# A change to a kernel

A Trainium2 kernel in Tile for eight cores. Each change is traced through the code before it is run; then its result is given, and at the end why.

## The inputs

From the reference program:

~~~python
kernel_name = 'mk_seq_preln_d1_jaxref_r8_647397'
~~~

The reference program's inputs, by name, type and shape, before any split over the cores:

~~~text
L0_attn_x: bfloat16 [1, 2048, 128]
L0_attn_W_in: bfloat16 [2564, 128]
L0_attn_dw_weight: bfloat16 [256, 4]
L0_attn_dw_bias: bfloat16 [256]
L0_attn_W_out: bfloat16 [128, 256]
L0_attn_skip: bfloat16 [256]
L0_attn_dt_bias: bfloat16 [4]
L0_attn_theta_raw: bfloat16 [4, 128]
L0_attn_k_raw: bfloat16 [4, 128]
L0_ffn_router_w: bfloat16 [128, 8]
L0_ffn_router_b: bfloat16 [8]
L0_ffn_sw1: bfloat16 [128, 256]
L0_ffn_sb1: bfloat16 [256]
L0_ffn_sw2: bfloat16 [256, 128]
L0_ffn_sb2: bfloat16 [128]
L0_ffn_rw1: bfloat16 [8, 128, 256]
L0_ffn_rb1: bfloat16 [8, 256]
L0_ffn_rw2: bfloat16 [8, 256, 128]
L0_ffn_rb2: bfloat16 [8, 128]
~~~

## The kernel

This version passes the check below. Parts that the changes do not touch are left out, as marked.

~~~python
import numpy as np
import ml_dtypes
import concourse.bass as bass
from concourse import mybir
BF = mybir.dt.bfloat16
H = mybir.dt.float16
F32 = mybir.dt.float32
AF = mybir.ActivationFunctionType
OP = mybir.AluOpType
HB = 0.2
DT_MIN, DT_MAX = 0.0001, 0.1
K_MAX = 0.5
LN_EPS = 1e-5
L2_EPS = 1e-8
NT = 16
NC = 32
NG = 4
def input_shard_spec():
    hd = ("core_a", "core_b")
    return {
        "L0_attn_dw_weight": (hd, None),
        "L0_attn_dw_bias": (hd,),
        "L0_attn_skip": (hd,),
        "L0_attn_dt_bias": (hd,),
        "L0_attn_theta_raw": (hd, "hbm"),
        "L0_attn_k_raw": (hd, "hbm"),
    }
def _consts():
    t = np.arange(128)
    c2, half, tau = t // 64, (t // 32) % 2, t % 32
# ... lines 31 to 47 left out
def kernel(tc, ins, outs):
    nc = tc.nc
    V, S, P, T = nc.vector, nc.scalar, nc.gpsimd, nc.tensor
# ... lines 51 to 57 left out
    with tc.sbuf_pool(name="sb", bufs=1) as sb, \
            tc.sbuf_pool(name="wk", bufs=2) as wk, \
            tc.tile_pool(name="pmm", bufs=3, space=bass.MemoryType.PSUM) as pmm, \
            tc.tile_pool(name="pe_", bufs=2, space=bass.MemoryType.PSUM) as pe_, \
            tc.tile_pool(name="pz", bufs=2, space=bass.MemoryType.PSUM) as pz, \
            tc.tile_pool(name="po", bufs=1, space=bass.MemoryType.PSUM) as po:
        def mm_tile(shape, dt=F32, nm="mm"):
            return pmm.tile(shape, dt, tag="mm", name=nm)
        def sc_tile(shape, dt=F32, nm="sc"):
            return pe_.tile(shape, dt, tag="e", name=nm)
        def z_tile(shape, dt=F32, nm="z"):
            return pz.tile(shape, dt, tag="z", name=nm)
        def o_tile(shape, dt=F32, nm="o"):
            return po.tile(shape, dt, tag="o", name=nm)
        def tsc(eng, o, a, s1, op0=OP.mult, s2=None, op1=None):
            if s2 is None:
                eng.tensor_scalar(out=o, in0=a, scalar1=s1, scalar2=None, op0=op0)
            else:
                eng.tensor_scalar(out=o, in0=a, scalar1=s1, scalar2=s2, op0=op0, op1=op1)
        def tt(eng, o, a, b, op=OP.mult):
            eng.tensor_tensor(out=o, in0=a, in1=b, op=op)
        def stt(eng, o, a, s, b, op0=OP.mult, op1=OP.add):
            eng.scalar_tensor_tensor(out=o, in0=a, scalar=s, in1=b, op0=op0, op1=op1)
        ms = tc.manual_schedule(engines={mybir.EngineType.PE, mybir.EngineType.Activation, mybir.EngineType.DVE, mybir.EngineType.Pool})
        ms.__enter__()
        W = g["W_in"]
        apid = nc.scalar.partition_id()
        ahead = apid // 2
        wdt = sb.tile([128, 1], BF, name="wdt")
        nc.scalar.dma_start(out=wdt[:], in_=W[bass.ds(512 + ahead, 1), :].rearrange("o d -> d o"))
        S.preload_act_table_set("natural_log_exp_and_others")
        cb = sb.tile([128, 128], BF, name="cb")
        nc.sync.dma_start(out=cb[:], in_=cb_d[:, :])
        idb = cb[:, :]
        xin = sb.tile([128, NT, 128], BF, name="xin")
# ... lines 93 to 95 left out
        tk = sb.tile([128, 2, 64], BF, name="tk")
        P.dma_start(out=tk[:, 0, :], in_=g["theta_raw"][0].partition_broadcast(128))
        P.dma_start(out=tk[:, 1, :], in_=g["k_raw"][0].partition_broadcast(128))
        cf = sb.tile([128, 256], F32, name="cf")
        nc.sync.dma_start(out=cf[:], in_=cf_d[:, :])
        dtb = sb.tile([128, 1], BF, name="dtb")
        nc.sync.dma_start(out=dtb[:], in_=g["dt_bias"][:].partition_broadcast(128))
        ch = sb.tile([128, 448], H, name="ch")
# ... lines 104 to 110 left out
        idh = ch[:, 0:128]
        cmask = ch[:, 128:256]
# ... lines 113 to 118 left out
        wxn = sb.tile([64, 128], BF, name="wxn")
        P.dma_start(out=wxn[:], in_=W[bass.ds(256 + head * 64, 64), :])
        wbc = sb.tile([128, 4, 128], BF, name="wbc")
        P.dma_start(out=wbc[:], in_=W[bass.ds(516 + head * 512, 512), :].rearrange("(g n) d -> n g d", n=128))
        dww = sb.tile([64, 4], BF, name="dww")
# ... lines 124 to 127 left out
        wn = sb.tile([64, 4, 128], BF, name="wn")
        for gi in range(4):
            nc.sync.dma_start(out=wn[:, gi, :], in_=W[bass.ds(516 + shead * 512 + snh * 64 + gi * 128, 64), :])
        dwb = sb.tile([1, 64], BF, name="dwb")
        nc.sync.dma_start(out=dwb[:], in_=g["dw_bias"][:].unsqueeze(0))
        skb = sb.tile([128, 64], BF, name="skb")
        nc.sync.dma_start(out=skb[:], in_=g["skip"][:].partition_broadcast(128))
        wzn = sb.tile([128, 2, 128], BF, name="wzn")
        nc.sync.dma_start(out=wzn[:], in_=W[0:256, :].rearrange("(k p) d -> p k d", p=128))
        won = sb.tile([128, 256], BF, name="won")
        nc.sync.dma_start(out=won[:], in_=g["W_out"][:, :])
        b1n = sb.tile([9, 256], BF, name="b1n")
        ones = sb.tile([128, 128], BF, name="ones")
        V.memset(ones[:], 1.0)
        ebase = sb.tile([128, 8], F32, name="ebase")
        V.memset(ebase[:], float(np.e))
        nhalf = sb.tile([128, 2], F32, name="nhalf")
        V.memset(nhalf[:], -0.5)
        XT = sb.tile([128, 4 + 2048], H, name="XT")
        V.memset(XT[:, 0:4], 0.0)
        U = sb.tile([128, NT, 2, 64], H, name="U")
        QTb = [sb.tile([128, 4, 3, 64], H, name=f"QTb{i}") for i in range(4)]
        E = sb.tile([64, 33, 33], F32, name="E")
        V.memset(E[:], 0.0)
        V.memset(E[:, :, 0:1], 1.0)
        FSf = [sb.tile([128, 8, 68], H, name=f"FSf{i}") for i in range(NG)]
        FSg = [sb.tile([128, 8, 68], H, name=f"FSg{i}") for i in range(NG)]
# ... lines 155 to 157 left out
        WT = sb.tile([128, 9, 128], H, name="WT")
        FG = sb.tile([128, 2, 33], F32, name="FG")
# ... lines 160 to 162 left out
        cc = sb.tile([128, 7], F32, name="cc")
        dt2 = sb.tile([128, 2, 4, NT], H, name="dt2")
        dsq = sb.tile([128, NT], F32, name="dsq")
        ek = sb.tile([128, 2, 64], F32, name="ek")
        akr = sb.tile([128, 64], F32, name="akr")
        akh = sb.tile([128, 64], H, name="akh")
        RR = sb.tile([128, NT, 64], H, name="RR")
        cps = z_tile([128, 8], F32, "cps")
        dps = z_tile([128, 16], F32, "dps")
        xr = sb.tile([128, 2048], BF, name="xr")
        def raw(q):
            tp = mm_tile([128, 4, 128], BF, "tr")
            for j in range(4):
                T.transpose(tp[:, j, :], xin[:, 4 * q + j, :], idb)
            S.copy(xr[:, 512 * q:512 * q + 512], tp[:].rearrange("p a b -> p (a b)"))
        def dtmm(q):
            for j in range(4):
                k = 4 * q + j
                T.matmul(dps[:, k:k + 1], xr[:, 128 * k:128 * k + 128], wdt[:], start=True, stop=True)
        st = sb.tile([128, NT, 6], F32, name="st")
        mean = sb.tile([128, NT], F32, name="mean")
        rstd = sb.tile([128, NT], F32, name="rstd")
        xn = sb.tile([128, NT, 128], H, name="xn")
        nsw = sb.tile([128, 2], F32, name="nsw")
        lna = sb.tile([128, NT], F32, name="lna")
        lnb = sb.tile([128, NT], F32, name="lnb")
        def lnstat(lo, hi):
            sl = slice(lo, hi)
            me, mo = st[:, sl, 1], st[:, sl, 4]
# ... lines 192 to 201 left out
        def xn_dve(k):
            tsc(V, xn[:, k, :], xin[:, k, :], mean[:, k:k + 1], OP.subtract, rstd[:, k:k + 1], OP.mult)
        def xt_T(q):
            tp = sc_tile([128, 4, 128], H, "tp")
            for j in range(4):
                T.transpose(tp[:, j, :], xn[:, 4 * q + j, :], idh)
            return tp
        def xt_copy(q, tp):
            S.copy(XT[:, 4 + 512 * q:516 + 512 * q], tp[:].rearrange("p a b -> p (a b)"))
        wnh = sb.tile([64, 4, 128], H, name="wnh")
        By, Bv, Cy, Cv = (wnh[:, i, :] for i in range(4))
        wxh = sb.tile([64, 128], H, name="wxh")
        dwf = sb.tile([64, 4], F32, name="dwf")
        DG = sb.tile([64, 10, 64], H, name="DG")
        dwbh = sb.tile([1, 64], BF, name="dwbh")
        skh = sb.tile([128, 64], F32, name="skh")
        PTs = sb.tile([128, NC, 2, 32], H, name="PTs")
        TTT = sb.tile([128, 2, 128], H, name="TTT")
# ... lines 220 to 222 left out
        P.tensor_copy(out=wxh[:], in_=wxn[:])
        P.tensor_copy(out=dwf[:], in_=dww[:])
        tt(P, DG[:, 5:9, :], id64.unsqueeze(1).to_broadcast([64, 4, 64]), dwf[:].unsqueeze(2).to_broadcast([64, 4, 64]))
        jk = o_tile([128, 512], F32, "jk")
        def keep_warm(n):
            for _ in range(n):
                T.matmul(jk[:, 0:256], idb, xr[:, 0:256], start=True, stop=True, skip_group_check=True)
# ... lines 230 to 248 left out
        nmr = sb.tile([128, 2], F32, name="nmr")
# ... lines 250 to 253 left out
        P.tensor_copy(out=wnh[:], in_=wn[:])
        P.tensor_copy(out=dwbh[:], in_=dwb[:])
        dt = sb.tile([128, NT], F32, name="dt")
        GR = sb.tile([128, 2, 128], H, name="GR")
# ... lines 258 to 280 left out
        P.tensor_copy(out=akh[:], in_=akr[:])
        tt(P, akh[64:128, :], akr[64:128, :], akh[64:128, :], OP.subtract)
        tt(P, RR[:], akh[:].unsqueeze(1).to_broadcast([128, NT, 64]), mk16.unsqueeze(2).to_broadcast([128, NT, 64]))
        dl = sb.tile([128, 2, NT, 2], F32, name="dl")
# ... lines 285 to 297 left out
        rho = sb.tile([64, 32], F32, name="rho")
        pf = sb.tile([64, 32], F32, name="pf")
        om = sb.tile([64, 32], F32, name="om")
        dth = sb.tile([128, NT], H, name="dth")
        V.tensor_copy(out=dth[:], in_=dt[:])
        tt(V, dsq[:], dt[:], dt[:])
        V.tensor_copy(out=dt2[:, 0, 0, :], in_=dt[:])
        xn_dve(5)
        V.tensor_copy(out=dt2[:, 0, 2, :], in_=dsq[:])
        tsc(V, om[:], dcp[:], -1.0 / HB, OP.mult, 1.0, OP.add)
        xn_dve(6)
        V.reciprocal(out=rho[:], in_=om[:])
        V.tensor_tensor_scan(out=pf[:], data0=om[:], data1=om[:], initial=1.0, op0=OP.mult, op1=OP.bypass)
        tsc(V, rho[:], rho[:], -1.0, OP.add)
        tS = sb.tile([128, 2, 2], F32, name="tS")
        tP = sb.tile([128, 2, 2, 16], F32, name="tP")
        def tables(eng):
            m = 1
            while m <= 16:
                eng.tensor_copy(out=tS[:, :, 0], in_=FG[:, :, m])
                tsc(eng, tS[:, 0, 1:2], FG[:, 1, m:m + 1], cnA)
                tsc(eng, tS[:, 1, 1:2], FG[:, 1, m:m + 1], cnk, OP.mult, FG[:, 0, m:m + 1], OP.add)
                tt(eng, tP[:, :, :, 0:m], FG[:, :, 1:m + 1].unsqueeze(1).to_broadcast([128, 2, 2, m]),
                   tS[:].unsqueeze(3).to_broadcast([128, 2, 2, m]))
                tt(eng, FG[:, :, m + 1:2 * m + 1], tP[:, :, 0, 0:m], tP[:, :, 1, 0:m], OP.add)
                m *= 2
# ... lines 324 to 336 left out
        WXT = sb.tile([128, 4, 64], H, name="WXT")
        XDT = sb.tile([128, 2048], H, name="XDT")
        u = sb.tile([128, NT, 64], H, name="u")
        nrm = sb.tile([128, 2, NT], F32, name="nrm")
        scu = sb.tile([128, NT], F32, name="scu")
        sku = sb.tile([128, NT, 64], F32, name="sku")
        LD2 = sb.tile([128, NT, 64], H, name="LD2")
        IVs = [sb.tile([128, 8, 2, 32], H, name=f"IV{i}") for i in range(NG)]
        WZT = sb.tile([128, 256], BF, name="WZT")
        WOT = sb.tile([128, 2, 128], BF, name="WOT")
        XTo = sb.tile([128, 256], H, name="XTo")
        sz = sb.tile([128, 2, 256], H, name="sz")
        b1T = sb.tile([128, 2, 9], F32, name="b1T")
        PP = sb.tile([64, 33, 33], H, name="PP")
        dtT = sb.tile([128, 128], H, name="dtT")
        nps = o_tile([128, 2, NT], F32, "nps")
        POOL_EN = (1, 3)
        ens, yps = {}, {}
        pairs = [(q, i) for q in range(4) for i in range(2)]
        def yp_mm(x):
            q, i = pairs[x]
            yp = (z_tile if x in (2, 7) else mm_tile)([128, 512], F32, "yp")
            T.matmul(yp[:], GR[:, i, :], XT[:, 4 + 512 * q:516 + 512 * q], start=True, stop=True)
            yps[x] = yp
            if x in POOL_EN:
                yc = wk.tile([128, 512], H, name="yc", bufs=3)
                S.copy(yc[:], yp[:])
                yps[x] = yc
        def en_mul(x, h=None):
            q, i = pairs[x]
            if not h:
                ens[x] = wk.tile([128, 512], H, name="en", bufs=8)
            en = ens[x]
            lo, hi = (0, 512) if h is None else (256 * h, 256 * h + 256)
            tt(P if x in POOL_EN else V, en[:, lo:hi], yps[x][:, lo:hi], XT[:, 4 + 512 * q + lo:4 + 512 * q + hi])
        def en_mm(x):
            q, i = pairs[x]
            for j in range(4):
                k = 4 * q + j
                T.matmul(nps[:, i, k:k + 1], ens[x][:, 128 * j:128 * j + 128], ones[:, 0:1], start=True, stop=True, skip_group_check=True)
        def ld(q):
            ldp = mm_tile([128, 4, 64], F32, "ldp")
            T.matmul(ldp[:], dtT[:], RR[:, 4 * q:4 * q + 4, :], start=True, stop=True)
            S.activation(LD2[:, 4 * q:4 * q + 4, :], ldp[:], AF.Ln, bias=1.0)
        def iv(gi):
            lp = sc_tile([128, 4, 128], F32, "lp")
            for j in range(4):
                k = 4 * gi + j
                for a in range(2):
                    T.matmul(lp[64 * a:64 * a + 64, j, :], LD2[:, k, :], trih, start=True, stop=True, skip_group_check=True)
            S.activation(IVs[gi][:].rearrange("p c a t -> p (c a t)"), lp[:].rearrange("p a b -> p (a b)"), AF.Exp, scale=-1.0)
        def weights(k0):
            ks = list(range(k0, min(k0 + 4, 9)))
            wp = sc_tile([128, 4, 128], F32, "wp")
            for k in ks:
                for h2 in range(2):
                    ts_ = terms[k][h2]
                    for n, (src, dg) in enumerate(ts_):
                        T.matmul(wp[:, k - k0, 64 * h2:64 * h2 + 64], src, dg, start=(n == 0), stop=(n == len(ts_) - 1), skip_group_check=True)
            S.copy(WT[:, k0:k0 + len(ks), :], wp[:, 0:len(ks), :])
        def xdt(q, eng):
            bc = (sc_tile if eng is P else mm_tile)([128, 4, 128], F32, "bc")
            for j in range(4):
                k = 4 * q + j
                T.matmul(bc[:, j, :], dth[:, k:k + 1].to_broadcast([128, 128]), idh, start=True, stop=True)
            src = bc
            if eng is P:
                src = wk.tile([128, 4, 128], H, name="bcs", bufs=3)
                S.copy(src[:], bc[:])
            def mul(lo=0, hi=512):
                tt(eng, XDT[:, 512 * q + lo:512 * q + hi], src[:].rearrange("p a b -> p (a b)")[:, lo:hi], XT[:, 4 + 512 * q + lo:4 + 512 * q + hi])
            return mul
        def conv(q, pieces=1):
            up = (mm_tile if q == 0 else sc_tile)([128, 8, 64], F32, "up")
            T.matmul(up[:], ones[0:1, 0:128], dwbh[:].unsqueeze(1).to_broadcast([1, 8, 64]), start=True, stop=False, skip_group_check=True)
            for k in range(8):
                tk0 = 4 + 128 * (8 * q + k)
                for j in range(4):
                    T.matmul(up[:, k, :], XT[:, tk0 - 3 + j:tk0 - 3 + j + 128], WXT[:, j, :], start=False, stop=(j == 3), skip_group_check=True)
                if pieces > 1 and (k + 1) % (8 // pieces) == 0:
                    yield
            S.activation(u[:, 8 * q:8 * q + 8, :], up[:], AF.Silu)
            yield
        def umul(eng, lo, hi):
            for c2 in range(2):
                ps = slice(64 * c2, 64 * c2 + 64)
                tt(eng, U[ps, lo:hi, c2, :], u[ps, lo:hi], scu[ps, lo:hi].unsqueeze(2).to_broadcast([64, hi - lo, 64]))
        def skmul(q):
            tt(P, sku[:, 8 * q:8 * q + 8], u[:, 8 * q:8 * q + 8], skh[:].unsqueeze(1).to_broadcast([128, 8, 64]))
        def inputs(gi):
            t0 = 512 * gi
            xs = XT[:, 4 + t0:516 + t0]
            xds = XDT[:, t0:t0 + 512]
            return xs, xds, *(v.rearrange("p (c a t) -> p c a t", c=8, a=2) for v in (xs, xds))
        def k_pa(gi):
            xs, xds, _, _ = inputs(gi)
            pa = mm_tile([128, 8, 2, 32], F32, "pa")
            paf = pa[:].rearrange("p c a t -> p (c a t)")
            T.matmul(paf, WT[:, 6, :], xds, start=True, stop=False)
            T.matmul(paf, WT[:, 0, :], xs, start=False, stop=True)
            return pa
        def k_pb(gi):
            _, _, xs4, xds4 = inputs(gi)
            pb = mm_tile([128, 8, 2, 32], F32, "pb")
            T.matmul(pb[:, :, 0, :], WT[:, 8, :], xds4[:, :, 0, :], start=True, stop=False, skip_group_check=True)
            T.matmul(pb[:, :, 1, :], WT[:, 7, :], xds4[:, :, 1, :], start=False, stop=False, skip_group_check=True)
            T.matmul(pb[:, :, 0, :], WT[:, 2, :], xs4[:, :, 0, :], start=False, stop=False, skip_group_check=True)
            T.matmul(pb[:, :, 1, :], WT[:, 1, :], xs4[:, :, 1, :], start=False, stop=True, skip_group_check=True)
            return pb
        def q_pa(gi):
            xs, _, _, _ = inputs(gi)
            pa = mm_tile([128, 8, 2, 32], F32, "pa")
            T.matmul(pa[:].rearrange("p c a t -> p (c a t)"), WT[:, 3, :], xs, start=True, stop=True)
            return pa
        def q_pb(gi):
            _, _, xs4, _ = inputs(gi)
            pb = mm_tile([128, 8, 2, 32], F32, "pb")
            T.matmul(pb[:, :, 0, :], WT[:, 4, :], xs4[:, :, 0, :], start=True, stop=False, skip_group_check=True)
            T.matmul(pb[:, :, 1, :], WT[:, 5, :], xs4[:, :, 1, :], start=False, stop=True, skip_group_check=True)
            return pb
        k0ab = []
        xown = sb.tile([128, 2, 128], BF, name="xown")
        w1 = sb.tile([128, 9, 256], BF, name="w1")
        w2 = sb.tile([128, 9, 2, 128], BF, name="w2")
        b2 = sb.tile([8, 128], BF, name="b2")
        b2s = sb.tile([1, 128], BF, name="b2s")
        rw = sb.tile([128, 8], BF, name="rw")
        rb = sb.tile([1, 8], BF, name="rb")
# ... lines 465 to 586 left out
        batches = {8: (1, 9), 16: (9, 17), 24: (17, 25), 28: (25, 29)}
        def scale(lo, hi):
            n = hi - lo
            tt(V, PP[:, lo:hi, :], E[:, lo:hi, :], pf[:, lo - 1:hi - 1].unsqueeze(2).to_broadcast([64, n, 33]))
        def emm(lo, hi):
            n = hi - lo
            ept = sc_tile([33, 8, 64], H, "ept")
            for i in range(lo, hi):
                T.transpose(ept[:, i - lo, :], PP[:, i, :], id64)
            S.copy(PTs[0:33, :, 1, lo - 1:hi - 1], ept[:, 0:n, 32:64].rearrange("p s c -> p c s"))
            S.copy(PTs[0:33, :, 0, 33 - hi:33 - lo].rearrange("p c s -> p s c")[:, ::-1, :], ept[:, 0:n, 0:32])
# ... lines 598 to 606 left out
        for _ in fl:
# ... lines 608 to 614 left out
        for _ in range(3):
            T.matmul(jk4[:, 0:256], idh, XT[:, 0:256], start=True, stop=True, skip_group_check=True)
        EP = sb.tile([33, 64], H, name="EP")
        epl = z_tile([33, 64], H, "epl")
        T.transpose(epl[:], PP[:, 32, :], id64)
        V.tensor_copy(out=EP[:], in_=epl[:])
        emm(29, 33)
        ep = z_tile([128, 2, 2, 32], F32, "ep")
        for fi in range(2):
            T.matmul(ep[:, fi, :, :].rearrange("p a c -> p (a c)"), TTT[0:33, fi, :], EP[:], start=True, stop=True, skip_group_check=True)
        ef = sb.tile([128, 2, 2, 32], F32, name="ef")
        V.tensor_copy(out=ef[:], in_=ep[:])
        f1, g1 = ef[:, 0, 1, 0:31], ef[:, 1, 1, 0:31]
        f2, g2 = ef[:, 0, 0, 1:32], ef[:, 1, 0, 1:32]
        t_ = sb.tile([128, 10, 31], F32, name="t_")
        Fp, Gp, m1, m2, m3, m4, de, rd, ro, rr = (t_[:, i, :] for i in range(10))
        SC = sb.tile([128, 31, 2], F32, name="SC")
        PSI = [sb.tile([128, 8, 2, 64], H, name=f"PSI{i}") for i in range(4)]
        def mkpsi(i, lo, hi, eng):
            n = hi - lo
            tt(eng, PSI[i][:, lo:hi], eeh.unsqueeze(1).unsqueeze(1).to_broadcast([128, n, 2, 64]),
               SC[:, 8 * i + lo:8 * i + hi, :].unsqueeze(3).to_broadcast([128, n, 2, 64]))
        def trans():
            tt(V, m2, g1, g2)
            tt(V, m1, f1, f2)
            tt(V, m3, f1, g2)
            tt(V, m4, g1, f2)
            stt(V, Fp, m2, cnA, m1)
            tt(V, m3, m3, m4, OP.add)
            stt(V, Gp, m2, cnk, m3)
            tt(V, m4, Fp, Fp)
            tsc(V, m1, Gp, cA)
            tsc(V, ro, Gp, cco)
            stt(V, m1, Fp, cnk, m1)
            stt(V, rd, Gp, ccd, Fp)
            tt(V, m1, m1, Gp)
            yield
            tt(V, de, m1, m4, OP.add)
            V.reciprocal(out=rr, in_=de)
            for lo, a, b in ((0, rd, ro), (64, ro, rd)):
                sl = slice(lo, lo + 64)
                tt(V, SC[sl, :, 0], a[sl], rr[sl])
                tt(V, SC[sl, :, 1], b[sl], rr[sl])
            mkpsi(0, 0, 4, P)
            mkpsi(0, 4, 8, P)
            yield
        O = sb.tile([128, NT, 64], H, name="O")
        KTs, QTs, KNs, STs = {}, {}, {}, {}
        def psi(c):
            return PSI[c // 8][:, c % 8, :, :].rearrange("p a b -> p (a b)")
        def field(gi, fi, tile_fn):
            fp = tile_fn([128, 8, 2, 32], F32, "fp")
            T.matmul(fp[:].rearrange("p c a t -> p (c a t)"), TTT[:, fi, :],
                     PTs[:, 8 * gi:8 * gi + 8, :, :].rearrange("p c a t -> p (c a t)"), start=True, stop=True)
            S.copy((FSf, FSg)[fi][gi][:].rearrange("p c (a t) -> p c a t", a=2)[:, :, :, 0:32], fp[:])
        def view(FS, off):
            return FS[:, :, 0:66].rearrange("p c (a t) -> p c a t", a=2)[:, :, :, off:off + 32]
        def prod1(gi, which, pa):
            p1 = wk.tile([128, 8, 2, 32], H, name="p1", bufs=6)
            tt(V, p1[:], pa[:], view(FSf[gi], which))
            return p1
        def prod2(gi, which, pb, p1, eng):
            if which == 0:
                KT = wk.tile([128, 8, 2, 32], H, name="KT", bufs=4)
                dst = KT[:].rearrange("p (j c) a t -> p j c (a t)", j=4)
                KTs[gi] = KT
            else:
                dst = QTb[gi][:, :, 0:3:2, :]
                QTs[gi] = QTb[gi]
            p2 = wk.tile([128, 8, 2, 32], H, name="p2", bufs=6)
            tt(V, p2[:], pb[:], view(FSg[gi], which))
            tt(eng, dst, p1[:].rearrange("p (j c) a t -> p j c (a t)", j=4), p2[:].rearrange("p (j c) a t -> p j c (a t)", j=4), OP.add)
        def ivmul(gi, which):
            iv_ = IVs[gi][:, :, which, :]
            if which == 0:
                dst = KTs[gi][:, :, 0, :]
            else:
                dst = QTs[gi][:, :, 0:3:2, 32:64]
                iv_ = iv_.rearrange("p (j c) t -> p j c t", j=4)
            tt(V, dst, dst, iv_)
        def kn(gi):
            KTf = KTs[gi][:].rearrange("p c a t -> p (c a t)")
            KN = wk.tile([128, 4, 128], H, name="KN", bufs=4)
            if gi == NG - 1:
                P.memset(KN[64:128, 3], 0.0)
            for lo, hi in ((0, 2), (2, 4)) if gi == 0 else ((0, 4),):
                kp = sc_tile([128, 4, 128], F32, "kp")
                for j in range(lo, hi):
                    for c2 in range(2):
                        c = 8 * gi + 2 * j + c2
                        if c < NC - 1:
                            T.matmul(kp[64 * c2:64 * c2 + 64, j, :], KTf[:, 128 * j + 64 * c2:128 * j + 64 * c2 + 64], psi(c), start=True, stop=True, skip_group_check=True)
                if hi < 4 or gi < NG - 1:
                    S.activation(KN[:, lo:hi], kp[:, lo:hi], AF.Copy, scale=1.0 / 16)
                else:
                    S.activation(KN[:, 0:3], kp[:, 0:3], AF.Copy, scale=1.0 / 16)
                    S.activation(KN[0:64, 3], kp[0:64, 3], AF.Copy, scale=1.0 / 16)
            KNs[gi] = KN
        def scores(gi):
            KTf = KTs[gi][:].rearrange("p c a t -> p (c a t)")
            sp = sc_tile([128, 4, 128], F32, "sp")
            for j in range(4):
                T.matmul(sp[:, j, :], KTf[:, 128 * j:128 * j + 128], QTs[gi][:, j, 0:3:2, :], start=True, stop=True)
            ST = wk.tile([128, 4, 128], H, name="ST", bufs=4)
            tt(V, ST[:], sp[:], cmask.unsqueeze(1).to_broadcast([128, 4, 128]))
            STs[gi] = ST
        zb = {}
        ops = {}
        def ostep(k):
            gi, j = k // 4, k % 4
            if gi not in ops:
                both = o_tile([128, 2, 4, 64], F32, "op_")
                ops[gi], ops[gi + 1] = both[:, 0], both[:, 1]
            op_ = ops[gi][:, j, :]
            for c2 in range(2):
                T.matmul(op_, STs[gi][:, j, :], U[:, k, c2, :], start=(c2 == 0), stop=False, skip_group_check=True)
            for c2 in range(2):
                if 2 * k + c2 > 0:
                    T.matmul(op_, QTs[gi][:, j, c2:c2 + 2, :].rearrange("p b t -> p (b t)"), zb[2 * k + c2][:], start=False, stop=(c2 == 1), skip_group_check=True)
# ... lines 734 to 737 left out
        field(0, 0, mm_tile)
        field(0, 1, sc_tile)
        xdt(1, P)()
        xdt(2, P)()
        next(conv(0))
        tr = trans()
        next(tr)
        p1 = prod1(0, 0, k0ab[0])
        next(tr)
        prod2(0, 0, k0ab[1], p1, V)
        ivmul(0, 0)
        umul(V, 0, 4)
        q0a = q_pa(0)
        q0b = q_pb(0)
        jk3 = o_tile([128, 512], F32, "jk3")
        for _ in range(2):
            T.matmul(jk3[:, 0:256], idh, XT[:, 0:256], start=True, stop=True, skip_group_check=True)
        kn(0)
        umul(P, 4, 8)
        p1 = prod1(0, 1, q0a)
        prod2(0, 1, q0b, p1, V)
        ivmul(0, 1)
        pt = {}
        cv = conv(1, 8)
        def field_mm(gi, fi):
            fp = mm_tile([128, 8, 2, 32], F32, "fp")
            T.matmul(fp[:].rearrange("p c a t -> p (c a t)"), TTT[:, fi, :],
                     PTs[:, 8 * gi:8 * gi + 8, :, :].rearrange("p c a t -> p (c a t)"), start=True, stop=True)
            pt["f", gi, fi] = fp
        def field_copy(gi, fi):
            S.copy((FSf, FSg)[fi][gi][:].rearrange("p c (a t) -> p c a t", a=2)[:, :, :, 0:32], pt["f", gi, fi][:])
        def sum_(gi, which):
            p1, p2 = pt["p", gi, which]
            if which == 0:
                KTs[gi] = wk.tile([128, 8, 2, 32], H, name="KT", bufs=4)
                dst = KTs[gi][:].rearrange("p (j c) a t -> p j c (a t)", j=4)
            else:
                QTs[gi] = QTb[gi]
                dst = QTs[gi][:, :, 0:3:2, :]
            tt(V, dst, *(p[:].rearrange("p (j c) a t -> p j c (a t)", j=4) for p in (p1, p2)), OP.add)
        def mul2(gi, which, pb):
            p2 = wk.tile([128, 8, 2, 32], H, name="p2", bufs=6)
            tt(V, p2[:], pb[:], view(FSg[gi], which))
            pt["p", gi, which] = pt["p1", gi, which], p2
        def mul1(gi, which, pa):
            pt["p1", gi, which] = prod1(gi, which, pa)
        def kn_mm(gi):
            KTf = KTs[gi][:].rearrange("p c a t -> p (c a t)")
            kp = pt["kp", gi] = sc_tile([128, 4, 128], F32, "kp")
            for j in range(4):
                for c2 in range(2):
                    c = 8 * gi + 2 * j + c2
                    if c < NC - 1:
                        T.matmul(kp[64 * c2:64 * c2 + 64, j, :], KTf[:, 128 * j + 64 * c2:128 * j + 64 * c2 + 64], psi(c), start=True, stop=True, skip_group_check=True)
        KN3 = wk.tile([128, 4, 128], H, name="KN", bufs=4)
        def kn_copy(gi):
            kp = pt["kp", gi]
            if gi < NG - 1:
                KN = wk.tile([128, 4, 128], H, name="KN", bufs=4)
                S.activation(KN[:], kp[:], AF.Copy, scale=1.0 / 16)
            else:
                KN = KN3
                S.activation(KN[:, 0:3], kp[:, 0:3], AF.Copy, scale=1.0 / 16)
                S.activation(KN[0:64, 3], kp[0:64, 3], AF.Copy, scale=1.0 / 16)
            KNs[gi] = KN
        def sp_mm(gi):
            KTf = KTs[gi][:].rearrange("p c a t -> p (c a t)")
            sp = pt["sp", gi] = sc_tile([128, 4, 128], F32, "sp")
            for j in range(4):
                T.matmul(sp[:, j, :], KTf[:, 128 * j:128 * j + 128], QTs[gi][:, j, 0:3:2, :], start=True, stop=True)
        def sp_mask(gi):
            ST = STs[gi] = wk.tile([128, 4, 128], H, name="ST", bufs=4)
            tt(V, ST[:], pt["sp", gi][:], cmask.unsqueeze(1).to_broadcast([128, 4, 128]))
        def z_mm(c):
            gi, k, c2 = c // 8, c // 2, c % 2
            zt_ = z_tile([128, 512], F32, "zps")
            zp = pt["z", c] = zt_[:, 0:64]
            T.matmul(zp, KNs[gi][:, k % 4, :], U[:, k, c2, :], start=True, stop=(c == 0), skip_group_check=True)
            if c > 0:
                n = 256 if c < 8 else 128
                T.matmul(zt_[:, 256:256 + n], idh, XT[:, 0:n], start=False, stop=False, skip_group_check=True)
                T.matmul(zp, psi(c), zb[c][:], start=False, stop=True, skip_group_check=True)
        def z_copy(c):
            zn = wk.tile([128, 64], H, tag="zb", bufs=31, name="zb")
            S.copy(zn[:], pt["z", c])
            zb[c + 1] = zn
        def o1(gi, lo, hi):
            tmp = pt["o", gi, lo] = wk.tile([128, 4, 64], F32, name="otmp", bufs=5)
            ks = slice(4 * gi + lo, 4 * gi + hi)
            tt(V, tmp[:, lo:hi], ops[gi][:, lo:hi], nrm[:, 1, ks].unsqueeze(2).to_broadcast([128, hi - lo, 64]))
        def o2(gi, lo, hi):
            ks = slice(4 * gi + lo, 4 * gi + hi)
            tt(V, O[:, ks, :], pt["o", gi, lo][:, lo:hi], sku[:, ks, :], OP.add)
        def bc_mm():
            bc = pt["bc"] = sc_tile([128, 4, 128], F32, "bc")
            for j in range(4):
                T.matmul(bc[:, j, :], dth[:, 12 + j:13 + j].to_broadcast([128, 128]), idh, start=True, stop=True)
        def bc_copy():
            pt["bcs"] = wk.tile([128, 4, 128], H, name="bcs", bufs=3)
            S.copy(pt["bcs"][:], pt["bc"][:])
        def x3():
            tt(P, XDT[:, 1536:2048], pt["bcs"][:].rearrange("p a b -> p (a b)"), XT[:, 4 + 1536:4 + 2048])
        def gate_T():
            zt = pt["zt"] = mm_tile([128, 4, 128], BF, "zt")
            for i in range(2):
                T.transpose(zt[:, i, :], wzn[:, i, :], idb)
                T.transpose(zt[:, 2 + i, :], won[:, 128 * i:128 * i + 128], idb)
        def gate_W():
            S.copy(WZT[:], pt["zt"][:, 0:2, :].rearrange("p a b -> p (a b)"))
            S.copy(WOT[:], pt["zt"][:, 2:4, :])
        def gate_mm():
            zgp = pt["zgp"] = mm_tile([128, 2, 256], F32, "zgp")
            for i in range(2):
                T.matmul(zgp[:, i, :], WZT[:, 128 * i:128 * i + 128], XTo[:], start=True, stop=True)
        def gate_act():
            S.activation(sz[:], pt["zgp"][:], AF.Silu)
        def bias_T():
            bp = pt["bp"] = mm_tile([128, 2, 10], BF, "bp")
            for i in range(2):
                T.transpose(bp[:, i, 0:9], b1n[:, 128 * i:128 * i + 128], idb[0:9, 0:9])
        def bias_copy():
            S.copy(b1T[:], pt["bp"][:, :, 0:9])
        def conv_mm(i):
            next(cv)
            next(cv)
        def keep(key, fn):
            def go(b):
                pt[key, b] = fn(b)
            return go
        steps = {
            "z": z_mm, "c": z_copy, "o": ostep,
# ... lines 869 to 871 left out
            "K": lambda b: mul1(b, 0, pt["ka", b]), "L": lambda b: mul2(b, 0, pt["kb", b]),
            "M": lambda b: sum_(b, 0), "N": lambda b: ivmul(b, 0),
            "Q": lambda b: mul1(b, 1, pt["qa", b]), "R": lambda b: mul2(b, 1, pt["qb", b]),
            "S": lambda b: sum_(b, 1), "T": lambda b: ivmul(b, 1),
            "kn": kn_mm, "KN": kn_copy, "sp": sp_mm, "ST": sp_mask,
# ... lines 877 to 879 left out
            "cv": conv_mm, "sk": skmul,
        }
        single = {
            "u": lambda: next(cv), "U8": lambda: umul(P, 8, 16), "bm": bc_mm, "bc": bc_copy, "X3": x3,
# ... lines 884 to 887 left out
        z0 c0 f1 h2 bm F1 Pb2 H2 z1 h1 km c1 ka1 z2 H1 K1 Pb1 c2 kb1 bc z3 Pa1 L1 M1 c3 sp0 Pb3 f2 z4 N1 c4 kb2 ST0 z5
        F2 ka2 c5 z6 kn1 c6 z7 cv0 K2 KN1 c7 z8 cv1 L2 M2 X3 c8 qa2 z9 Pa2 Q2 cv2 c9 qa1 z10 Q1 cv3 o0 c10 N2 sk0 z11
        qb2 u f3 c11 z12 c12 R2 S2 kn2 z13 c13 F3 qb1 z14 ka3 c14 R1 U8 z15 KN2 sk1 c15 h3 z16 S1 c16 H3 kb3 T2 z17 o2
        T1 K3 L3 c17 o1 z18 sp1 Pa3 c18 z19 c19 qa3 M3 z20 qb3 N3 c20 Q3 z21 c21 kn3 ST1 z22 c22 zt KN3 o3 z23 o7 c23
        o5 bp z24 R3 o6 o4 c24 z25 S3 bT A0 sp2 c25 z26 T3 c26 sp3 A1 z27 c27 z28 c28 B0 ST3 z29 B1 o12 ST2 o13 c29
        A30 z30 o8 c30 o14 o15 o10 o11 B30 A31 B31 o9 WO A2 zg sz B2
# ... lines 894 to 901 left out
        REC = sb.tile([128, 8, 2, 64], H, name="REC")
# ... lines 903 to 911 left out
        def keep_warm2(n):
            for _ in range(n):
                T.matmul(jk2[:], idh, XT[:, 0:512], start=True, stop=True, skip_group_check=True)
        keep_warm2(2)
        yT = sb.tile([128, 2, 256], H, name="yT")
# ... lines 917 to 924 left out
        x1 = sb.tile([128, 2, 128], F32, name="x1")
        st2 = sb.tile([128, 2, 6], F32, name="st2")
        mv = sb.tile([128, 2, 2], F32, name="mv")
        rs2 = sb.tile([128, 2], F32, name="rs2")
        xn2 = sb.tile([128, 2, 128], H, name="xn2")
        x2T = sb.tile([128, 256], H, name="x2T")
# ... lines 931 to 948 left out
        V.tensor_copy(out=x2T[:], in_=x2p[:].rearrange("p a b -> p (a b)"))
        h1 = sb.tile([128, 9, 2, 256], H, name="h1")
        seq = [8, 0, 1, 2, 3, 4, 5, 6, 7]
        hps = {}
        def up_mm(e):
            hp = mm_tile([128, 2, 256], F32, "hp")
            for hh in range(2):
                T.matmul(hp[:, hh, :], w1[:, e, 128 * hh:128 * hh + 128], x2T[:], start=True, stop=True)
            hps[e] = hp
        def up_act(e):
            for hh in range(2):
                S.activation(h1[:, e, hh, :], hps[e][:, hh, :], AF.Gelu, bias=b1T[:, hh, e:e + 1])
# ... lines 961 to 965 left out
        lg = sb.tile([128, 2, 8], F32, name="lg")
        top = sb.tile([128, 2, 8], F32, name="top")
        nmx = sb.tile([128, 2], F32, name="nmx")
        th = sb.tile([128, 2, 8], F32, name="th")
        den = sb.tile([128, 2, 8], F32, name="den")
        ex = sb.tile([128, 2, 8], F32, name="ex")
        msk = sb.tile([128, 2, 8], F32, name="msk")
        sm = sb.tile([128, 2], F32, name="sm")
        wt = sb.tile([128, 2, 8], F32, name="wt")
        wtb = sb.tile([128, 2, 8], H, name="wtb")
        V.tensor_copy(out=lg[:], in_=rp[:])
# ... lines 977 to 988 left out
        V.reciprocal(out=den[:], in_=den[:])
        tt(V, ex[:], ex[:], den[:])
        V.reduce_sum(out=sm[:], in_=ex[:], axis=mybir.AxisListType.X)
        tt(V, ex[:], ex[:], msk[:])
        V.reciprocal(out=sm[:], in_=sm[:])
        tt(V, wt[:], ex[:], sm[:].unsqueeze(2).to_broadcast([128, 2, 8]))
        V.tensor_copy(out=wtb[:], in_=wt[:])
# ... lines 996 to 1001 left out
        yo = sb.tile([128, 2, 128], BF, name="yo")
        wtT = sb.tile([8, 256], H, name="wtT")
        pes = {}
        def down(e):
            pe = sc_tile([128, 2, 128], F32, "pe")
            for hh in range(2):
                for k in range(2):
                    T.matmul(pe[:, k, :], h1[:, e, hh, 128 * k:128 * k + 128], w2[:, e, hh, :], start=(hh == 0 and k == 0), stop=(hh == 1), skip_group_check=True)
            for k in range(2):
                dst = yo[:, k, :] if e == 7 else x1[:, k, :]
                stt(V, dst, pe[:, k, :], wt[:, k, e:e + 1], x1[:, k, :])
# ... lines 1013 to 1027 left out
        EV = sb.tile([128, 8, 256], BF, name="EV")
# ... lines 1029 to 1037 left out
~~~

## The check

Each version is built for the chip and then run in the instruction-level simulator with its race detector on. The run must end, and the outputs must be finite and agree with the reference within bounds. A version can fail by a data race, a semaphore race, a deadlock, NaN or inf, wrong values, a read of memory that it has not written, or a refusal by the build. The simulator fills memory that was never written with NaN and refuses most reads of bytes that still belong to an earlier tile. Tile gives a tile its slot at its first write; tiles of one tag take their slots in the order in which the code first writes them, while other ready work may be reordered; a deadlock over slots is found when the kernel is built.

## Change 1, to the kernel above

~~~diff
--- before.py
+++ after.py
@@ -623,7 +623,6 @@
         for fi in range(2):
             T.matmul(ep[:, fi, :, :].rearrange("p a c -> p (a c)"), TTT[0:33, fi, :], EP[:], start=True, stop=True, skip_group_check=True)
         ef = sb.tile([128, 2, 2, 32], F32, name="ef")
-        V.tensor_copy(out=ef[:], in_=ep[:])
         f1, g1 = ef[:, 0, 1, 0:31], ef[:, 1, 1, 0:31]
         f2, g2 = ef[:, 0, 0, 1:32], ef[:, 1, 0, 1:32]
         t_ = sb.tile([128, 10, 31], F32, name="t_")
@@ -634,97 +633,52 @@
             n = hi - lo
             tt(eng, PSI[i][:, lo:hi], eeh.unsqueeze(1).unsqueeze(1).to_broadcast([128, n, 2, 64]),
                SC[:, 8 * i + lo:8 * i + hi, :].unsqueeze(3).to_broadcast([128, n, 2, 64]))
-        def trans():
+        def tA():
             tt(V, m2, g1, g2)
             tt(V, m1, f1, f2)
             tt(V, m3, f1, g2)
             tt(V, m4, g1, f2)
+        def tB():
             stt(V, Fp, m2, cnA, m1)
             tt(V, m3, m3, m4, OP.add)
+        def tC():
             stt(V, Gp, m2, cnk, m3)
             tt(V, m4, Fp, Fp)
+        def tD():
             tsc(V, m1, Gp, cA)
             tsc(V, ro, Gp, cco)
             stt(V, m1, Fp, cnk, m1)
             stt(V, rd, Gp, ccd, Fp)
-            tt(V, m1, m1, Gp)
-            yield
-            tt(V, de, m1, m4, OP.add)
-            V.reciprocal(out=rr, in_=de)
+        def tH():
             for lo, a, b in ((0, rd, ro), (64, ro, rd)):
                 sl = slice(lo, lo + 64)
                 tt(V, SC[sl, :, 0], a[sl], rr[sl])
                 tt(V, SC[sl, :, 1], b[sl], rr[sl])
-            mkpsi(0, 0, 4, P)
-            mkpsi(0, 4, 8, P)
-            yield
         O = sb.tile([128, NT, 64], H, name="O")
         KTs, QTs, KNs, STs = {}, {}, {}, {}
         def psi(c):
             return PSI[c // 8][:, c % 8, :, :].rearrange("p a b -> p (a b)")
-        def field(gi, fi, tile_fn):
-            fp = tile_fn([128, 8, 2, 32], F32, "fp")
-            T.matmul(fp[:].rearrange("p c a t -> p (c a t)"), TTT[:, fi, :],
-                     PTs[:, 8 * gi:8 * gi + 8, :, :].rearrange("p c a t -> p (c a t)"), start=True, stop=True)
-            S.copy((FSf, FSg)[fi][gi][:].rearrange("p c (a t) -> p c a t", a=2)[:, :, :, 0:32], fp[:])
         def view(FS, off):
             return FS[:, :, 0:66].rearrange("p c (a t) -> p c a t", a=2)[:, :, :, off:off + 32]
         def prod1(gi, which, pa):
             p1 = wk.tile([128, 8, 2, 32], H, name="p1", bufs=6)
             tt(V, p1[:], pa[:], view(FSf[gi], which))
             return p1
-        def prod2(gi, which, pb, p1, eng):
+        def ivmul(gi, which, lo=0, hi=8):
+            iv_ = IVs[gi][:, lo:hi, which, :]
             if which == 0:
-                KT = wk.tile([128, 8, 2, 32], H, name="KT", bufs=4)
-                dst = KT[:].rearrange("p (j c) a t -> p j c (a t)", j=4)
-                KTs[gi] = KT
-            else:
-                dst = QTb[gi][:, :, 0:3:2, :]
-                QTs[gi] = QTb[gi]
-            p2 = wk.tile([128, 8, 2, 32], H, name="p2", bufs=6)
-            tt(V, p2[:], pb[:], view(FSg[gi], which))
-            tt(eng, dst, p1[:].rearrange("p (j c) a t -> p j c (a t)", j=4), p2[:].rearrange("p (j c) a t -> p j c (a t)", j=4), OP.add)
-        def ivmul(gi, which):
-            iv_ = IVs[gi][:, :, which, :]
-            if which == 0:
-                dst = KTs[gi][:, :, 0, :]
+                dst = KTs[gi][:, lo:hi, 0, :]
             else:
                 dst = QTs[gi][:, :, 0:3:2, 32:64]
                 iv_ = iv_.rearrange("p (j c) t -> p j c t", j=4)
             tt(V, dst, dst, iv_)
-        def kn(gi):
-            KTf = KTs[gi][:].rearrange("p c a t -> p (c a t)")
-            KN = wk.tile([128, 4, 128], H, name="KN", bufs=4)
-            if gi == NG - 1:
-                P.memset(KN[64:128, 3], 0.0)
-            for lo, hi in ((0, 2), (2, 4)) if gi == 0 else ((0, 4),):
-                kp = sc_tile([128, 4, 128], F32, "kp")
-                for j in range(lo, hi):
-                    for c2 in range(2):
-                        c = 8 * gi + 2 * j + c2
-                        if c < NC - 1:
-                            T.matmul(kp[64 * c2:64 * c2 + 64, j, :], KTf[:, 128 * j + 64 * c2:128 * j + 64 * c2 + 64], psi(c), start=True, stop=True, skip_group_check=True)
-                if hi < 4 or gi < NG - 1:
-                    S.activation(KN[:, lo:hi], kp[:, lo:hi], AF.Copy, scale=1.0 / 16)
-                else:
-                    S.activation(KN[:, 0:3], kp[:, 0:3], AF.Copy, scale=1.0 / 16)
-                    S.activation(KN[0:64, 3], kp[0:64, 3], AF.Copy, scale=1.0 / 16)
-            KNs[gi] = KN
-        def scores(gi):
-            KTf = KTs[gi][:].rearrange("p c a t -> p (c a t)")
-            sp = sc_tile([128, 4, 128], F32, "sp")
-            for j in range(4):
-                T.matmul(sp[:, j, :], KTf[:, 128 * j:128 * j + 128], QTs[gi][:, j, 0:3:2, :], start=True, stop=True)
-            ST = wk.tile([128, 4, 128], H, name="ST", bufs=4)
-            tt(V, ST[:], sp[:], cmask.unsqueeze(1).to_broadcast([128, 4, 128]))
-            STs[gi] = ST
         zb = {}
         ops = {}
         def ostep(k):
             gi, j = k // 4, k % 4
             if gi not in ops:
                 both = o_tile([128, 2, 4, 64], F32, "op_")
-                ops[gi], ops[gi + 1] = both[:, 0], both[:, 1]
+                ops[gi - gi % 2], ops[gi - gi % 2 + 1] = both[:, 0], both[:, 1]
             op_ = ops[gi][:, j, :]
             for c2 in range(2):
                 T.matmul(op_, STs[gi][:, j, :], U[:, k, c2, :], start=(c2 == 0), stop=False, skip_group_check=True)
@@ -735,71 +689,53 @@
             P.memset(QTb[i][:, :, 1, :], 0.0)
         P.memset(U[64:128, :, 0, :], 0.0)
         P.memset(U[0:64, :, 1, :], 0.0)
-        field(0, 0, mm_tile)
-        field(0, 1, sc_tile)
-        xdt(1, P)()
-        xdt(2, P)()
-        next(conv(0))
-        tr = trans()
-        next(tr)
-        p1 = prod1(0, 0, k0ab[0])
-        next(tr)
-        prod2(0, 0, k0ab[1], p1, V)
-        ivmul(0, 0)
-        umul(V, 0, 4)
-        q0a = q_pa(0)
-        q0b = q_pb(0)
-        jk3 = o_tile([128, 512], F32, "jk3")
-        for _ in range(2):
-            T.matmul(jk3[:, 0:256], idh, XT[:, 0:256], start=True, stop=True, skip_group_check=True)
-        kn(0)
-        umul(P, 4, 8)
-        p1 = prod1(0, 1, q0a)
-        prod2(0, 1, q0b, p1, V)
-        ivmul(0, 1)
         pt = {}
+        pt["ka", 0], pt["kb", 0] = k0ab
         cv = conv(1, 8)
+        dv = conv(0, 8)
         def field_mm(gi, fi):
-            fp = mm_tile([128, 8, 2, 32], F32, "fp")
+            fp = (mm_tile if gi + fi != 1 or gi else sc_tile)([128, 8, 2, 32], F32, "fp")
             T.matmul(fp[:].rearrange("p c a t -> p (c a t)"), TTT[:, fi, :],
                      PTs[:, 8 * gi:8 * gi + 8, :, :].rearrange("p c a t -> p (c a t)"), start=True, stop=True)
             pt["f", gi, fi] = fp
         def field_copy(gi, fi):
             S.copy((FSf, FSg)[fi][gi][:].rearrange("p c (a t) -> p c a t", a=2)[:, :, :, 0:32], pt["f", gi, fi][:])
-        def sum_(gi, which):
-            p1, p2 = pt["p", gi, which]
+        def sum_(gi, which, lo=0, hi=8):
+            p1, p2 = pt["p1", gi, which], pt["p2", gi, which]
+            n = (hi - lo) // 2
             if which == 0:
-                KTs[gi] = wk.tile([128, 8, 2, 32], H, name="KT", bufs=4)
-                dst = KTs[gi][:].rearrange("p (j c) a t -> p j c (a t)", j=4)
+                if lo == 0:
+                    KTs[gi] = wk.tile([128, 8, 2, 32], H, name="KT", bufs=4)
+                dst = KTs[gi][:, lo:hi].rearrange("p (j c) a t -> p j c (a t)", j=n)
             else:
                 QTs[gi] = QTb[gi]
                 dst = QTs[gi][:, :, 0:3:2, :]
-            tt(V, dst, *(p[:].rearrange("p (j c) a t -> p j c (a t)", j=4) for p in (p1, p2)), OP.add)
-        def mul2(gi, which, pb):
-            p2 = wk.tile([128, 8, 2, 32], H, name="p2", bufs=6)
-            tt(V, p2[:], pb[:], view(FSg[gi], which))
-            pt["p", gi, which] = pt["p1", gi, which], p2
+            tt(V, dst, *(p[:, lo:hi].rearrange("p (j c) a t -> p j c (a t)", j=n) for p in (p1, p2)), OP.add)
+        def mul2(gi, which, pb, lo=0, hi=8):
+            if lo == 0:
+                pt["p2", gi, which] = wk.tile([128, 8, 2, 32], H, name="p2", bufs=6)
+            tt(V, pt["p2", gi, which][:, lo:hi], pb[:, lo:hi], view(FSg[gi], which)[:, lo:hi])
         def mul1(gi, which, pa):
             pt["p1", gi, which] = prod1(gi, which, pa)
-        def kn_mm(gi):
+        def kn_mm(gi, lo=0, hi=4):
             KTf = KTs[gi][:].rearrange("p c a t -> p (c a t)")
-            kp = pt["kp", gi] = sc_tile([128, 4, 128], F32, "kp")
-            for j in range(4):
+            kp = pt["kp", gi, lo] = sc_tile([128, 4, 128], F32, "kp")
+            for j in range(lo, hi):
                 for c2 in range(2):
                     c = 8 * gi + 2 * j + c2
                     if c < NC - 1:
                         T.matmul(kp[64 * c2:64 * c2 + 64, j, :], KTf[:, 128 * j + 64 * c2:128 * j + 64 * c2 + 64], psi(c), start=True, stop=True, skip_group_check=True)
         KN3 = wk.tile([128, 4, 128], H, name="KN", bufs=4)
-        def kn_copy(gi):
-            kp = pt["kp", gi]
+        def kn_copy(gi, lo=0, hi=4):
+            kp = pt["kp", gi, lo]
             if gi < NG - 1:
-                KN = wk.tile([128, 4, 128], H, name="KN", bufs=4)
-                S.activation(KN[:], kp[:], AF.Copy, scale=1.0 / 16)
+                if lo == 0:
+                    KNs[gi] = wk.tile([128, 4, 128], H, name="KN", bufs=4)
+                S.activation(KNs[gi][:, lo:hi], kp[:, lo:hi], AF.Copy, scale=1.0 / 16)
             else:
-                KN = KN3
-                S.activation(KN[:, 0:3], kp[:, 0:3], AF.Copy, scale=1.0 / 16)
-                S.activation(KN[0:64, 3], kp[0:64, 3], AF.Copy, scale=1.0 / 16)
-            KNs[gi] = KN
+                KNs[gi] = KN3
+                S.activation(KN3[:, 0:3], kp[:, 0:3], AF.Copy, scale=1.0 / 16)
+                S.activation(KN3[0:64, 3], kp[0:64, 3], AF.Copy, scale=1.0 / 16)
         def sp_mm(gi):
             KTf = KTs[gi][:].rearrange("p c a t -> p (c a t)")
             sp = pt["sp", gi] = sc_tile([128, 4, 128], F32, "sp")
@@ -828,15 +764,15 @@
         def o2(gi, lo, hi):
             ks = slice(4 * gi + lo, 4 * gi + hi)
             tt(V, O[:, ks, :], pt["o", gi, lo][:, lo:hi], sku[:, ks, :], OP.add)
-        def bc_mm():
-            bc = pt["bc"] = sc_tile([128, 4, 128], F32, "bc")
+        def bc_mm(q):
+            bc = pt["bc", q] = sc_tile([128, 4, 128], F32, "bc")
             for j in range(4):
-                T.matmul(bc[:, j, :], dth[:, 12 + j:13 + j].to_broadcast([128, 128]), idh, start=True, stop=True)
-        def bc_copy():
-            pt["bcs"] = wk.tile([128, 4, 128], H, name="bcs", bufs=3)
-            S.copy(pt["bcs"][:], pt["bc"][:])
-        def x3():
-            tt(P, XDT[:, 1536:2048], pt["bcs"][:].rearrange("p a b -> p (a b)"), XT[:, 4 + 1536:4 + 2048])
+                T.matmul(bc[:, j, :], dth[:, 4 * q + j:4 * q + j + 1].to_broadcast([128, 128]), idh, start=True, stop=True)
+        def bc_copy(q):
+            pt["bcs", q] = wk.tile([128, 4, 128], H, name="bcs", bufs=3)
+            S.copy(pt["bcs", q][:], pt["bc", q][:])
+        def x_mul(q):
+            tt(P, XDT[:, 512 * q:512 * q + 512], pt["bcs", q][:].rearrange("p a b -> p (a b)"), XT[:, 4 + 512 * q:516 + 512 * q])
         def gate_T():
             zt = pt["zt"] = mm_tile([128, 4, 128], BF, "zt")
             for i in range(2):
@@ -857,40 +793,55 @@
                 T.transpose(bp[:, i, 0:9], b1n[:, 128 * i:128 * i + 128], idb[0:9, 0:9])
         def bias_copy():
             S.copy(b1T[:], pt["bp"][:, :, 0:9])
-        def conv_mm(i):
-            next(cv)
-            next(cv)
+        def conv_mm(it):
+            next(it)
+            next(it)
         def keep(key, fn):
             def go(b):
                 pt[key, b] = fn(b)
             return go
+        zero = {0: (0, 4), 9: (4, 8)}
+        def kpart(fn, b, *a):
+            lo, hi = zero.get(b, (0, 8))
+            fn(b % 9, 0, *a, lo, hi)
+        def kpart4(fn, b):
+            lo, hi = {0: (0, 2), 9: (2, 4)}.get(b, (0, 4))
+            fn(b % 9, lo, hi)
         steps = {
+            "bm": bc_mm, "bc": bc_copy, "X": x_mul, "d": lambda b: conv_mm(dv),
             "z": z_mm, "c": z_copy, "o": ostep,
             "f": lambda b: field_mm(b, 0), "h": lambda b: field_mm(b, 1),
             "F": lambda b: field_copy(b, 0), "H": lambda b: field_copy(b, 1),
             "ka": keep("ka", k_pa), "kb": keep("kb", k_pb), "qa": keep("qa", q_pa), "qb": keep("qb", q_pb),
-            "K": lambda b: mul1(b, 0, pt["ka", b]), "L": lambda b: mul2(b, 0, pt["kb", b]),
-            "M": lambda b: sum_(b, 0), "N": lambda b: ivmul(b, 0),
+            "K": lambda b: mul1(b, 0, pt["ka", b]), "L": lambda b: kpart(mul2, b, pt["kb", b % 9]),
+            "M": lambda b: kpart(sum_, b), "N": lambda b: kpart(ivmul, b),
             "Q": lambda b: mul1(b, 1, pt["qa", b]), "R": lambda b: mul2(b, 1, pt["qb", b]),
             "S": lambda b: sum_(b, 1), "T": lambda b: ivmul(b, 1),
-            "kn": kn_mm, "KN": kn_copy, "sp": sp_mm, "ST": sp_mask,
+            "kn": lambda b: kpart4(kn_mm, b), "KN": lambda b: kpart4(kn_copy, b), "sp": sp_mm, "ST": sp_mask,
             "A": lambda b: o1(b, 0, 4) if b < 4 else o1(3, 2 * (b - 30), 2 * (b - 30) + 2),
             "B": lambda b: o2(b, 0, 4) if b < 4 else o2(3, 2 * (b - 30), 2 * (b - 30) + 2),
             "Pa": lambda b: mkpsi(b, 0, 4, P), "Pb": lambda b: mkpsi(b, 4, 8 if b < NG - 1 else 7, P),
-            "cv": conv_mm, "sk": skmul,
+            "cv": lambda b: conv_mm(cv), "sk": skmul,
         }
         single = {
-            "u": lambda: next(cv), "U8": lambda: umul(P, 8, 16), "bm": bc_mm, "bc": bc_copy, "X3": x3,
+            "u": lambda: next(cv), "u0": lambda: next(dv), "U8": lambda: umul(P, 8, 16),
+            "U0": lambda: umul(V, 0, 2), "U2": lambda: umul(V, 2, 4), "U4": lambda: umul(P, 4, 8),
+            "ini": lambda: None, "ef": lambda: V.tensor_copy(out=ef[:], in_=ep[:]),
+            "tA": tA, "tB": tB, "tC": tC, "tD": tD, "tE": lambda: tt(V, m1, m1, Gp),
+            "tF": lambda: tt(V, de, m1, m4, OP.add), "tG": lambda: V.reciprocal(out=rr, in_=de), "tH": tH,
+            "Pz": lambda: mkpsi(0, 0, 2, V), "Py": lambda: mkpsi(0, 2, 4, P), "Pb0": lambda: mkpsi(0, 4, 8, P),
             "zt": gate_T, "WO": gate_W, "zg": gate_mm, "sz": gate_act, "bp": bias_T, "bT": bias_copy,
             "km": lambda: P.memset(KN3[64:128, 3], 0.0),
         }
         plan = """
-        z0 c0 f1 h2 bm F1 Pb2 H2 z1 h1 km c1 ka1 z2 H1 K1 Pb1 c2 kb1 bc z3 Pa1 L1 M1 c3 sp0 Pb3 f2 z4 N1 c4 kb2 ST0 z5
-        F2 ka2 c5 z6 kn1 c6 z7 cv0 K2 KN1 c7 z8 cv1 L2 M2 X3 c8 qa2 z9 Pa2 Q2 cv2 c9 qa1 z10 Q1 cv3 o0 c10 N2 sk0 z11
-        qb2 u f3 c11 z12 c12 R2 S2 kn2 z13 c13 F3 qb1 z14 ka3 c14 R1 U8 z15 KN2 sk1 c15 h3 z16 S1 c16 H3 kb3 T2 z17 o2
-        T1 K3 L3 c17 o1 z18 sp1 Pa3 c18 z19 c19 qa3 M3 z20 qb3 N3 c20 Q3 z21 c21 kn3 ST1 z22 c22 zt KN3 o3 z23 o7 c23
-        o5 bp z24 R3 o6 o4 c24 z25 S3 bT A0 sp2 c25 z26 T3 c26 sp3 A1 z27 c27 z28 c28 B0 ST3 z29 B1 o12 ST2 o13 c29
-        A30 z30 o8 c30 o14 o15 o10 o11 B30 A31 B31 o9 WO A2 zg sz B2
+        bm1 ini ef f0 cv0 tA tB bc1 h0 tC F0 H0 d0 bm2 K0 km d1 X1 f1 tD L0 d2 tE tF bc2 M0 tG d3 N0 tH cv1 L9 F1 X2
+        bm3 Py u0 h1 Pz bc3 cv2 M9 ka1 U0 Pb0 K1 H1 kn0 f2 Pb1 N9 KN0 kb1 z0 F2 qa1 c0 z1 c1 Pa1 L1 kn9 KN9 h2 z2 c2
+        qb1 Q1 z3 ka2 U4 M1 U2 H2 N1 c3 Pb2 z4 c4 kn1 z5 qa0 c5 KN1 Pb3 z6 R1 kb2 K2 c6 S1 z7 f3 c7 Q0 z8 L2 T1 M2 c8
+        qb0 cv3 z9 F3 c9 u sp1 X3 qa2 z10 R0 h3 Pa2 N2 c10 z11 c11 qb2 z12 kn2 Q2 c12 z13 H3 ST1 R2 c13 U8 ka3 KN2 z14
+        S0 kb3 c14 z15 c15 qa3 z16 c16 o7 K3 T0 o5 z17 c17 Pa3 L3 Q3 M3 qb3 S2 z18 N3 bp o6 o4 c18 z19 sp0 c19 R3 z20
+        zt c20 bT z21 c21 sk0 kn3 z22 ST0 c22 T2 A1 o1 z23 S3 KN3 o2 o0 c23 B1 o3 T3 z24 c24 A0 sp2 z25 c25 ST2 z26
+        c26 sp3 z27 sk1 B0 c27 ST3 o11 z28 c28 o10 o8 o9 z29 o13 o12 c29 z30 A2 c30 WO A30 o14 B2 o15 B30 A31 B31 zg
+        sz
         """
         for w in plan.split():
             if w in single:
~~~

### Trace

1. Hunks in order.
- `V.tensor_copy(out=ef[:], in_=ep[:])` moves to plan step `ef`; it reads a `z` PSUM tile.
- `trans` becomes `tA`–`tD`, `tH` and lambdas for `tE`, `tF`, `tG`; SBUF `t_`, `SC`.
- `field`, `prod2`, `kn`, `scores` go; `ivmul`, `sum_`, `mul2`, `kn_mm`, `kn_copy` gain `lo, hi`; tags `KT`, `p2`, `KN`, `e`.
- `ostep` indexes `ops` by `gi - gi % 2`; tag `o`.
- The straight-line prologue, `jk3` included, goes; `conv(0, 8)` becomes `dv`, holding an `mm` slot.
- `bm`, `bc`, `X` take a group number; `bcs` keeps 3 buffers.
- Tokens 0 and 9 split group 0 in halves; the plan is rewritten.

2. `trans` split. Old order on V: m2, m1, m3, m4, Fp, m3, Gp, m4, m1, ro, m1, rd, m1, de, rr, SC. Plan order: `tA tB … tC … tD … tE tF … tG … tH`. The sequence of V operations over `t_` is the same, so each of m1, m3 and m4 keeps its writer. Does something read `ef` before it is written? `f1, g1` are only views, and `ef` stands before `tA`. `ep` was written by PE before the plan. Closed.

3. PSI(0). Old: two Pool calls, 0:4 and 4:8. New: `Pz` (V, 0:2), `Py` (Pool, 2:4), `Pb0` (Pool, 4:8), all after `tH`. `Pb0` is a key of `single`, which the loop tests first, so `mkpsi(0, 4, 8, P)` runs. The pieces cover 0..7 and are disjoint. `kn0` uses psi(0..3), after `Pz` and `Py`; `kn9` uses psi(4..7), after `Pb0`. The operands are SBUF, legal on V and Pool.

4. Halves of group 0. `L0`: `zero[0] = (0, 4)`, `mul2(0, 0, pb, 0, 4)` makes the `p2` tile. `M0` makes KT, n = 2, and the rearrange of `[:, 0:4]` gives j=2, c=2; both operands agree. `N0` scales 0:4. `L9`: 9 % 9 = 0, `pt["kb", 0]`, range (4, 8); p2 is not remade since lo is 4. `M9` and `N9` do the same for 4:8. For b = 1..3 the default (0, 8) holds. `kn0` runs j = 0, 1, KTf columns 0..255, which is chunks 0..3, written by `M0`/`N0`. `kn9` runs j = 2, 3 after `N9`. `KN0` makes the tile and copies 0:2; `KN9` copies 2:4 from `pt["kp", 0, 2]`. `z0`..`z3` read k = 0, 1; `z4` reads k = 2, after `KN9`. No unwritten half is read.

5. Does every `next` on the generators land? `conv(q, 8)` yields after each of 8 values of k, since `8 // pieces` is 1. `d0 d1 d2 d3` make 8 calls, then `u0` runs the Silu. `cv0..cv3` and `u` do so for the second. `U0` reads u after `u0`; `U8` follows `u`. The bank keeps one `start=True`; matmuls in between go to other tiles. Each k reads `XT`, finished earlier. Closed.

6. Slots of `mm` (3), with the deadlock in question. At entry `pa0`, `pb0` are held; `f0` makes three. `F0` frees that one, `d0` takes it for `up`. `K0` frees `pa0`; `f1` takes it: pb0, up, fp10. `L9` and `F1` free two, `u0` the third. `h1`, `ka1`, (K1, H1 free), `f2`, `kb1`, (F2), `qa1`, (L1), `h2`, `qb1`: three held. `Q1` frees before `ka2`; `H2` before `qa0`; `R1` before `kb2`; `K2` before `f3`. Then Q0, L2 free; `qb0`; F3; `qa2`; R0; `h3`, `qb2`: three. Q2, H3, R2 free; `ka3 kb3 qa3` make three; K3, L3, Q3 free; `qb3`, `bp`, (R3), `zt`, `bT`, `WO`, `zg`. The count never passes three, and every release stands earlier in the plan than the allocation that needs it. With each engine following plan order, all waits point backwards.

7. Slots of `e` (2). `bm1`, then `cv0` takes `up` and holds it until `u`. The remaining slot passes: `bc1` frees for `h0` (fp01 uses `sc_tile`, as gi=0, fi=1); `H0` for `bm2`; `bc2` for `bm3`; `bc3` for `kn0`; `KN0` for `kn9`; `KN9` for `kn1`; `KN1` for none before `u`. Then `sp1`, `kn2`; ST1, KN2; `sp0`, `kn3`; ST0, KN3; `sp2`, ST2, `sp3`, ST3. Never three. Closed as step 6.

8. SBUF rotation. KN: `km`, KN0, KN1, KN2 are four tiles for 4 buffers. KT: four. p1: eight tiles, 6 buffers, first written K0, K1, Q1, K2, Q0, Q2, K3, Q3; the seventh needs K0's, last read by `M9`, the eighth K1's, last read by `M1`, both earlier. p2 order L0, L1, R1, L2, R0, R2, L3, R3: L3 needs the slot read last by `M9`, R3 that of `M1`. ST: four. zb: 31 copies for 31 buffers. otmp: A1, A0, A2, A30, A31, five.

9. Scan operands. `zb[c]` must exist at `z_mm(c)`: c3 precedes z4, c9 precedes z10, c29 precedes z30. U: `U0` before z0, `U2` before z4, `U4` before z8, `U8` before z16. psi: `Pa1`/`Pb1` before z8; `Pa2`/`Pb2` before z16; `Pa3`/`Pb3` before z24. KN: KN1 before z8, KN2 before z16, KN3 before z24. Each writer comes first; z30 reads KN3 rows 64:128, zeroed by `km`.

10. Does the `o` tile suffer? `o7` comes first: gi = 1, so `ops[0], ops[1]` are set correctly, where the old line would have set 1 and 2. It needs ST1 and zb[14], zb[15]; c14 precedes. o5, o6, o4 follow; then `A1` reads on V while `o1` is next on PE in the same bank. The PSUM page of the Trainium skill makes two engines in one bank and quadrant an error, but both accesses are to one tile, and Tile serialises same-bank pairs of two engines. `o1`'s `start=True` clears only bits, not data (same page), and groups in `op_` are issued whole. `A0` and `A1` precede `o11`, which needs the single slot. `A30` needs o12, o13; o15 needs zb[31], after c30. Closed.

11. Projections. X1 before ka1, X2 before ka2, X3 before ka3. F1/H1 precede K1/L1; F2/H2 precede K2/L2; F3/H3 precede K3/L3; Q0 and R0 use F0, H0. S0..S3 each have Q and R before; T follows S; `sp1` after T1, `sp0` after T0, `sp2` after T2, `sp3` after T3. `sk0` precedes B1 and B0; `sk1` precedes B2. All sixteen `o` steps, 31 `z`, and `A`/`B` 0, 1, 2, 30, 31 appear.

12. The token parser and users of removed names after the plan are left out; nothing printed still calls `field`, `xdt` past the plan start, `kn` or `scores`. No new SBUF tile appears, so space does not grow.

13. Weighing: no fault found. The riskiest new access is `o1` writing the bank that `A1` reads, closed by both being views of one tile `both`; next the `mm` rotation at `f1`, closed by `K0` preceding it. The forecast is a pass, with the remainder on the unseen lines.

Verdict before the run: it passes the check (chance of passing: 88 in 100).

### Result

The version passed the check.

## Why change 1 passed

A near version deadlocked:

~~~text
concourse.bass_interp.DeadlockException: Deadlock detected!
Tile op__1242 (needed by I-1243, InstMatmult from kernel.py::684) is waiting for a slot of tag 'o' of pool 'po' (bufs=1); all of that tag's slots are held by op__1144.
If the tiles on a line above must be live at the same time, raise bufs= for their tag or give some of them another tag.
Core 0, ins I-1244, InstMatmult from kernel.py::684 deadlocked waiting for instruction I-1243, InstMatmult from kernel.py::684 to start in instruction I-1244
Core 0, ins I-1245, InstMatmult from kernel.py::687 deadlocked waiting for instruction I-1244, InstMatmult from kernel.py::684 to start in instruction I-1245
[cut]
~~~

From that version to this one:

~~~diff
--- before.py
+++ after.py
@@ -679,5 +679,5 @@
             if gi not in ops:
                 both = o_tile([128, 2, 4, 64], F32, "op_")
-                ops[gi], ops[gi + 1] = both[:, 0], both[:, 1]
+                ops[gi - gi % 2], ops[gi - gi % 2 + 1] = both[:, 0], both[:, 1]
             op_ = ops[gi][:, j, :]
             for c2 in range(2):
~~~

The weakest place is the tag `o`, which has one buffer, under a plan whose first `o` step is `o7`. For k = 7, gi is 1. `ops[gi - gi % 2], ops[gi - gi % 2 + 1] = both[:, 0], both[:, 1]` binds ops[0] and ops[1], so `o5 o6 o4` and then `o1 o2 o0 o3` write one tile. `A1` and `A0` read it, both before `o11`. `o11` then allocates the second tile, for groups 2 and 3, and no later step touches the first.

The near version kept `ops[gi], ops[gi + 1]`. There `o7` bound ops[1] and ops[2]. At `o1`, gi = 0 was missing, so a second tile was asked for. The first was still needed by `o11 o10 o8 o9` and `A2` through ops[2], and those matmuls stand behind `o1` on the tensor engine. The message fits: op__1242 waits for tag `o`, whose slot op__1144 holds, and I-1244 and I-1245 queue behind I-1243. That op__1144 is `o7`'s tile and op__1242 `o1`'s is likely, as the message names no step.

The rule comes from the message and the code: with one buffer, no access that a tile still needs may stand queued behind the next tile's first write, as `o11 o10 o8 o9` do behind `o1` on the tensor engine. The old plan ran `o0` first, so groups 0 and 1 shared a tile. Later `o12` (gi = 3) and `o8` (gi = 2) each asked for one, but `A0` and `A1` stood before `o12` and `A30` before `o8`, so each tile's last access came before the next tile's first write.

On a chip. No chip run of this version is shown, and a pass in the simulator leaves that open.

The trace in hindsight. The forecast was right. Step 10 decided it: the new indexing binds groups 0 and 1 to one tile, and `A0` and `A1` precede `o11`, which needs the single slot. It noted that the old line "would have set 1 and 2" but did not follow that to the deadlock. Step 13 named the shared bank of `o1` and `A1` as the riskiest access instead of the slot.

Recounted: 16 `o` steps, 31 `z` and 31 `c`, at most three live `mm` tiles and two `e` tiles in the plan.

Step 5 took `XT` as finished earlier, and step 6's entry state of `pa0` and `pb0` rests on left-out lines; so does step 12. The pass settles these doubts for the build and the simulator.

To carry over. When a plan reorders steps that create a tile on first use, run the order by hand against the indexing that decides which later steps share that tile, and check that its last access precedes the next first write of a single-buffer tag.
